# A change to a kernel

A Trainium2 kernel in raw Bass. Each change is traced through the code before it is run; then its result is given, and at the end why.

## The inputs

From the reference program:

~~~python
kernel_name = 'mk_adaln_d1_jaxref_r4_392f64'
~~~

The reference program's inputs, by name, type and shape:

~~~text
L0_attn_x: float32 [8, 512, 256]
L0_attn_gamma_h: float32 [256]
L0_attn_wq_h: float32 [256, 512]
L0_attn_wkv_h: float32 [256, 1024]
L0_attn_wo_h: float32 [512, 256]
L0_attn_ln_g: float32 [256]
L0_attn_ln_b: float32 [256]
L0_attn_wqkv_l: float32 [256, 1536]
L0_attn_wo_l: float32 [512, 256]
L0_attn_rt_q: float32 [256]
L0_attn_rt_kv: float32 [256]
L0_ffn_W_fc: float32 [1024, 256]
L0_ffn_W_proj: float32 [256, 1024]
L0_c: float32 [8, 256]
L0_wmod: float32 [256, 1536]
~~~

## The kernel

This version passes the check below. Parts that the changes do not touch are left out, as marked.

~~~python
from contextlib import ExitStack
import numpy as np
import concourse.bass as bass
from concourse import mybir
F32 = mybir.dt.float32
F32R = mybir.dt.float32r
BF16 = mybir.dt.bfloat16
I32 = mybir.dt.int32
ALU = mybir.AluOpType
ACT = mybir.ActivationFunctionType
AX = mybir.AxisListType
P = 128
B, N, D = 8, 512, 256
# ... lines 14 to 16 left out
SEL = 256
F = 4 * D
STEPS = 5
T = N // P
KD = D // P
PAIRS = H // 2
NW = N // W
FT = F // P
WF_HIGH = 3 * KD
LOW_PARTS = 3 * KD + 1
LIGHT = PAIRS * T
HEAVY = PAIRS * (SEL // P)
SLOTS = LIGHT + HEAVY
SCALE = DH ** -0.5
BANKS = 2
SLOT_UNITS = {
    0: [("HT", 0), ("K", 1), ("HT", 1)],
    1: [("V", 3), ("HO", 0)],
    2: [("HO", 1)],
    3: [("Q", 2)],
    4: [("K", 2), ("LO", 3)],
    5: [("Q", 3)],
    6: [("K", 3)],
    7: [("HV", 1)],
    8: [("HV", 0)],
    9: [("Z3", 0), ("Z3", 1), ("HQ", 0)],
    10: [("HK", 0), ("FC", 0)],
    11: [("FC", 1), ("SR", 0)],
    12: [("FC", 2), ("YA", 0)],
    13: [("FC", 3), ("YA", 1)],
    14: [("FC", 4), ("YA", 2), ("RK", 0), ("SR", 1)],
    15: [("FC", 5), ("YA", 3)],
    16: [("HQ", 1), ("FC", 6), ("YA", 4)],
    17: [("HK", 1), ("FC", 7), ("YA", 5)],
    18: [("YA", 6), ("ZT", 0), ("ZT", 1), ("RK", 1)],
    19: [("YA", 7), ("NQ", 0)],
    20: [("NK", 0), ("NV", 0)],
    21: [("LO", 0), ("NV", 1)],
    22: [("LO", 1), ("NQ", 1)],
    23: [("LO", 2), ("NV", 2)],
}
LAST_ORDER = [*range(LIGHT // 2), *range(LIGHT, SLOTS)] + [p * T + m for m in range(T) for p in (2, 3)]
LAST_UNITS = {
    0: [("HT", 0), ("K", 1), ("HT", 1)],
    1: [("V", 3), ("HO", 0), ("HO", 1)],
    2: [("HQ", 0)],
    3: [("HK", 0), ("LO", 3)],
    4: [("HV", 1)],
    5: [("HQ", 1)],
    6: [("HK", 1)],
    7: [("HV", 0)],
    8: [("Z3", 0), ("Z3", 1)],
    9: [("FC", 0), ("Q", 2)],
    10: [("FC", 1), ("K", 2)],
    11: [("FC", 2), ("YA", 0)],
    12: [("FC", 3), ("YA", 1)],
    13: [("Q", 3), ("FC", 4), ("YA", 2)],
    14: [("K", 3)],
    15: [("FC", 5), ("YA", 3)],
    16: [("FC", 6), ("YA", 4)],
    17: [("FC", 7), ("YA", 5)],
    18: [("HX", 0), ("HX", 1)],
    19: [("YA", 6), ("YA", 7)],
# ... lines 80 to 85 stand in the diff
EARLIER_UNITS = [(k, i) for k in ("HO", "Z3", "FC", "YA") for i in range(FT)] + [("LO", T - 1)]
PROJECTED_AHEAD = [("NQ", 1), ("NV", 0), ("NV", 1), ("NV", 2)]
def slot_units(slot, first, last):
    if last:
        return LAST_UNITS.get(slot, [])
    units = [u for u in SLOT_UNITS[slot] if not (first and u in EARLIER_UNITS)]
    return units + FIRST_UNITS.get(slot, []) if first else units
def slot_at(position, last):
    return LAST_ORDER[position] if last and 0 <= position < SLOTS else position % SLOTS
def iteration_units(first, last):
    return [u for s in range(SLOTS) for u in slot_units(s, first, last)]
SEGMENTS = {
    "setup": [("SC", 0), ("MB", 0), ("MC", 0)] + [("MR", i) for i in range(3)],
    "start": [("ZT", 0), ("ZT", 1), ("SR", 0), ("NQ", 0), ("NK", 0), ("RK", 0), ("NV", 0), ("SR", 1), ("NV", 1),
              ("NQ", 1), ("NV", 2), ("RK", 1)],
    "first": iteration_units(True, False),
    "loop": iteration_units(False, False),
    "last": iteration_units(False, True),
    "tail": [("LX", 2), ("LX", 3), ("Z3", 0), ("Z3", 1), ("FC", 0), ("FC", 1), ("FC", 2), ("YA", 0),
             ("Z3", 2), ("Z3", 3)]
            + [u for i in range(3, 2 * FT) for u in (("FC", i), ("YA", i - 2))]
            + [("YA", 2 * FT - 2), ("YA", 2 * FT - 1)],
}
BANKED = {s: [u for u in units if u[0] != "YA"] for s, units in SEGMENTS.items()}
# ... lines 110 to 130 left out
    bank, before = i % BANKS, i // BANKS
# ... lines 132 to 138 left out
def chunk_tokens(segment, i):
    if segment == "tail":
        half, f = divmod(i, FT)
        return f, slice(half * N // 2, (half + 1) * N // 2)
    return i, slice(0, N)
def norm_tokens(segment, i):
    half, k = divmod(i, KD)
    tiles = half_tiles(half if segment == "tail" else None)
    return k, tiles, slice(tiles.start * P, tiles.stop * P)
def half_tiles(half):
    return range(T) if half is None else range(half * T // 2, (half + 1) * T // 2)
def score_columns(s, part):
    if s >= LIGHT:
        return 0, SEL
    m = s % T
    return (W if m == 0 and part == 0 else 0), (2 * W if m == T - 1 and part == 1 else 3 * W)
def probs_columns(s, part):
    lo, hi = score_columns(s, part)
# ... lines 157 to 163 stand in the diff
        def sb(name, shape, dt=F32):
            return ctx.enter_context(nc.sbuf_tensor(name, shape, dt))
        def sem(name):
            return ctx.enter_context(nc.semaphore(name))
        mod_rows = nc.dram_tensor("mod_rows", [B, 4 * D], F32, kind="Internal").ap()
        sorted_rows = [nc.dram_tensor(f"sorted_rows{r}", [N, D], F32, kind="Internal").ap() for r in range(2)]
        routed_out = nc.dram_tensor("routed_out", [N, D], F32, kind="Internal").ap()
# ... lines 171 to 196 left out
        full = sb("full", [P, 2, N])
        xT = [sb(f"xT{i}", [P, KD, N], F32R) for i in range(2)]
# ... lines 199 to 204 left out
        tie = late[:, 1536:1792].bitcast(BF16).rearrange("p (t n) -> p t n", t=T)
        qT = sb("qT", [P, 2, N])
# ... lines 207 to 213 stand in the diff
        row_inv = sb("row_inv", [P, 3, 2])
        loT = sb("loT", [P, PAIRS, N])
# ... lines 216 to 224 left out
        lx = sb("lx", [P, T, D])
        gathered = hn
        x2 = sb("x2", [P, T, D])
# ... lines 228 to 248 stand in the diff
        mod_norm, mod_gate, gates, gates_abs = (v[0:B, i, :] for i in range(4))
        gates_sign = probsT[0:B, :]
        ps_scores = ctx.enter_context(nc.psum_tensor("ps_scores", [P, 2, 512], F32))
        ps_turned = ctx.enter_context(nc.psum_tensor("ps_turned", [P, 2, 512], F32))
        ps_pT = ps_turned[:, :, 0:SEL]
        ps_oT = ps_turned[:, :, SEL:SEL + P]
# ... lines 255 to 259 left out
        zeros_made = sem("zeros_made")
        zero_rows_stored = sem("zero_rows_stored")
# ... lines 262 to 269 left out
        wmlp_loaded = sem("wmlp_loaded")
# ... lines 271 to 277 left out
        low_made = sem("low_made")
# ... lines 279 to 301 left out
        xT_high = sem("xT_high")
        xT_low = sem("xT_low")
# ... lines 304 to 344 left out
            return wprojT[part][:, 2 * i:2 * i + 2, :].rearrange("p a n -> p (a n)")
        def low_made_of(segment, b, i):
            if segment != "tail":
# ... lines 348 to 354 stand in the diff
            return b - 1 if u == ("LO", T - 1) else b
        def x2_rows(n):
            return x2_last if n == B - 1 else x2
        def square_low(eng, segment, b, i):
            _, cols = chunk_tokens(segment, i)
            low, count = low_made_of(segment, b, i)
            squared, square = (hid_squared, hid_square[:, cols]) if low is hid_low else \
                (tail_squared, hid_square[:, N // 2:N])
            if segment == "tail" and i % 2 == 0:
                square = hid_square[:, 0:N // 2]
            wait_drained(eng, segment, b, ("FC", i))
            if segment == "tail" and i == 1:
                eng.wait_ge(hid_low, FT * (B - 1))
            elif segment == "tail" or i > 0:
# ... lines 369 to 375 left out
        def final(eng, n, half):
            sp2 = spikes[:, half, :].rearrange("p (t d) -> p t d", t=2)
            eng.wait_ge(gate_b_loaded, 16 * n + 16)
            eng.wait_ge(y_free, 2 * n + half + 3)
            eng.tensor_tensor(sp2, sp2, gate_b[:, :].unsqueeze(1).to_broadcast([P, 2, D]),
                              ALU.mult).then_inc(out_chain, 1)
            eng.wait_ge(out_chain, 2 * n + half + 1)
            eng.tensor_tensor(sp2, sp2, x2_rows(n)[:, 2 * half:2 * half + 2, :], ALU.add).then_inc(final_ready, 1)
# ... lines 384 to 387 left out
        def _(sp):
# ... lines 389 to 397 left out
                sp.dma_start(router[:, i, :], a.partition_broadcast(P)).then_inc(small_loaded, 16)
            load_wmod(slice(2 * D, 6 * D), wmod_rest_loaded)
# ... lines 400 to 413 stand in the diff
            sp.dma_start(raw_wkv[0], wkv_h[0:P, :]).then_inc(wr_loaded, 16)
            sp.wait_ge(mod_ready, 1)
# ... lines 416 to 418 left out
            def mod_row(n, first, last):
                row = mod_rows[n:n + 1, first * D:last * D] if isinstance(n, int) else \
                    mod_rows[bass.ds(n, 1), first * D:last * D]
# ... lines 422 to 425 left out
            def load_sorted(segment, n):
                sp.wait_ge(scattered, 128 * n + 128)
                seal_waits(sp)
                if segment != "start":
                    wait_drained(sp, segment, n - 1, ("HT", 1))
                for r in range(2):
                    sp.dma_start(routed[:, r, :, :], sorted_rows[r][N - SEL:N, :].rearrange(
# ... lines 433 to 437 left out
            def store_ho(segment, b, kind="HO"):
# ... lines 439 to 441 left out
                sp.dma_start(routed_out[N - SEL:N, :].rearrange("(t p) d -> p t d", p=P),
                             ho).then_inc(ho_stored, 16)
            def iteration(segment, b, first=False, last=False):
                if not last:
                    sp.wait_ge(xT_high, 2 * b + 2)
                    sp.dma_start(xa[:, :, :], batch(x, b + 1)).then_inc(x_loaded, 16)
                    sp.wait_ge(xT_low, 2 * b + 2)
                    sp.dma_start(mod_a[:, :, :].rearrange("p a d -> p (a d)"),
                                 mod_row(b + 1, 0, 2)).then_inc(mod_a_loaded, 16)
                if not first:
                    sp.wait_ge(final_ready, 2 * b - 1)
                    sp.dma_start(gate_b[:, :], mod_row(b - 1, 3, 4)).then_inc(gate_b_loaded, 16)
                    store_ho(segment, b)
                    wait_drained(sp, segment, b, ("LO", 3))
                sp.dma_start(gate_a[:, :], mod_row(b, 2, 3)).then_inc(gate_a_loaded, 16)
                if not first:
# ... lines 458 to 460 left out
                sp.dma_start(lx[:, :, :], batch(x, b)).then_inc(lx_loaded, 16)
# ... lines 462 to 464 left out
                    store_ho(segment, b, "HX")
                if not first:
# ... lines 467 to 472 stand in the diff
            iteration("last", B - 1, last=True)
            sp.wait_ge(final_ready, 2 * B - 1)
# ... lines 475 to 479 left out
        def _(pool):
# ... lines 481 to 485 left out
            pool.affine_select(out=ident[:, :], in_=ident[:, :], compare_op=ALU.not_equal, fill=1.0, base=0,
                               pattern=[[-1, P]], channel_multiplier=1).then_inc(consts_made, 1)
# ... lines 488 to 494 stand in the diff
                ts = slice(tiles.start, tiles.stop)
                pool.tensor_scalar(veps[:, i, ts], mv[:, i, ts, 1], 1e-5, 1.0, ALU.add, ALU.mult).then_inc(chain, 1)
                pool.wait_ge(chain, count)
                return pool.tensor_tensor(rstd[:, i, ts], veps[:, i, ts], neg_half[:, ts], ALU.pow)
            def rstd1(n):
# ... lines 500 to 502 left out
            def rstd2(n):
# ... lines 504 to 508 left out
                pool.tensor_tensor(musq[:, :], musq[:, :], mv[:, 1, :, 1], ALU.add).then_inc(pool_chain, 1)
# ... lines 510 to 514 left out
            def norm_rows(segment, n):
                pool.wait_ge(h1_ready, n + 1)
                if segment == "loop":
                    wait_drained(pool, segment, n - 1, ("Z3", 1))
# ... lines 519 to 523 left out
            def scatter(segment, n, r, t):
                if t == 0:
                    wait_drained(pool, segment, n - 1, ("RK", r))
                    pool.wait_ge(hn_ready, n + 1)
                    if not (isinstance(n, int) and n == 0):
                        pool.wait_ge(sorted_loaded, 32 * n)
                    seal_waits(pool)
                pool.indirect_dma_start(out=sorted_rows[r], out_offset=bass.IndirectOffsetOnAxis(
                    ap=rank[:, r, t:t + 1], axis=0), in_=hn[:, t, :], in_offset=None).then_inc(scattered, 16)
# ... lines 533 to 538 left out
            def gather(n, last, in_tail=False):
                pool.wait_ge(rank_saved, n + 1)
                pool.wait_ge(ho_stored, 16 * n + 16)
                if not last:
                    pool.wait_ge(scattered, 128 * n + 256)
                if in_tail:
                    wait_drained(pool, "last", n, ("Z3", 0), ("Z3", 1))
                seal_waits(pool)
                for t in range(T):
                    there = tail_gathered if in_tail and t >= T // 2 else rows_gathered
                    pool.indirect_dma_start(out=gathered[:, t, :], out_offset=None, in_=routed_out,
                                            in_offset=bass.IndirectOffsetOnAxis(ap=rank_kept[:, t:t + 1], axis=0)
                                            ).then_inc(there, 16)
            def rstd3(n, half=None):
                count = n + 1 + (half or 0)
                pool.wait_ge(mv3_ready, count)
                seal_waits(pool)
                rstd_of(2, pool_chain3, count, half_tiles(half)).then_inc(rstd3_ready, 1)
            def low_part(segment, b, k):
                wait_drained(pool, segment, b, ("ZT", k))
                pool.wait_ge(xT_high, 2 * b + k + 3)
                pool.tensor_tensor(xT[1][:, k, :], full[:, k, :], xT[0][:, k, :].bitcast(F32),
                                   ALU.subtract).then_inc(xT_low, 1)
            def add_x(segment, b, u):
# ... lines 563 to 567 left out
                pool.tensor_tensor(lx[:, t, :], lx[:, t, :], rows, ALU.add).then_inc(lx_ready, 1)
            def unit(segment, b, u):
                kind, i = u
                if kind == "FC":
                    if segment != "tail" or i % 2 == 0:
                        square_low(pool, segment, b, i)
                elif kind == "ZT":
                    low_part(segment, b, i)
                elif kind in ("LO", "LX"):
                    add_x(segment, b, u)
            def iteration(segment, b, first=False, last=False):
# ... lines 579 to 613 stand in the diff
                for t in range(T):
                    scatter("start", 0, r, t)
            iteration("first", 0, first=True)
# ... lines 617 to 619 left out
            rstd3(B - 1, 0)
            add_x("tail", B, ("LX", 2))
            add_x("tail", B, ("LX", 3))
            rstd3(B - 1, 1)
            for u in SEGMENTS["tail"]:
                if u[0] != "LX":
                    unit("tail", B, u)
            final(pool, B - 1, 0)
        @block.scalar
        def _(act):
# ... lines 630 to 641 left out
            def query(segment, b, unit):
                kind, i = unit
                ps, free = drain(segment, b, unit)
                dst = qT_r[:, 2 * i:2 * i + 2, :] if kind == "HQ" else qT[:, i % 2, :]
                src = ps[:, :].rearrange("p (a n) -> p a n", a=2) if kind == "HQ" else ps[:, :]
                act.activation(dst, src, ACT.Copy, scale=-SCALE).then_inc(free, 1)
            def unit(segment, b, u):
                kind, i = u
                if kind in ("Q", "NQ", "HQ"):
                    query(segment, b, u)
                elif kind in ("K", "NK"):
                    ps, free = drain(segment, b, u)
                    act.activation(kT[:, i % 2, :], ps[:, :], ACT.Copy).then_inc(free, 1)
                elif kind == "HK":
# ... lines 656 to 667 left out
                elif kind == "Z3":
                    ps, free = drain(segment, b, u)
                    n = b - 1
                    act.wait_ge(xT_low, 2 * B if segment == "tail" else 2 * b + 2)
                    if segment == "loop":
                        act.wait_ge(h1_ready, b + 2)
                    if segment == "tail":
# ... lines 675 to 679 left out
                elif kind in ("WF", "WP"):
                    ps, _ = drain(segment, b, u)
                    act.activation(mlp_weight(0, u), ps[:, :], ACT.Copy).then_inc(high_made, 1)
                elif kind == "SR":
# ... lines 684 to 687 left out
                elif kind == "HT":
                    ps, _ = drain(segment, b, u)
                    for k in range(KD):
                        ins = act.activation(hT[0][:, i, k, :], ps[:, k * SEL:(k + 1) * SEL], ACT.Identity,
                                             scale=gamma_cols[:, 1, k:k + 1])
                    ins.then_inc(hT_high, 1)
                elif kind == "FC":
# ... lines 695 to 698 left out
                    elif segment in ("last", "tail"):
# ... lines 700 to 703 left out
                    if i >= 2 or segment == "tail" or segment == "last":
# ... lines 705 to 709 left out
                act.activation(wq_r[0][:, k, :], raw_wq[:, k, :], ACT.Copy).then_inc(high_made, 1)
                act.activation(wkv_r[0][:, k, :], raw_wkv[k], ACT.Copy).then_inc(high_made, 1)
            def exp_step(n, s):
# ... lines 713 to 719 stand in the diff
                                         ps_scores[:, part, lo:hi], ACT.Exp,
                                         bias=row_min[:, n % 3, part:part + 1], scale=-1.0,
                                         accum_out=row_sum[:, n % 3, part:part + 1])
                ins.then_inc(exp_ready, 1)
            def normalize(n, s):
                act.wait_ge(inv_ready, n + 1)
                for part in range(2):
                    rows = probs[:, probs_buffer(n), probs_columns(s, part)]
                    ins = act.activation(rows, rows, ACT.Identity, scale=row_inv[:, n % 3, part:part + 1])
                ins.then_inc(probs_ready, 1)
            def copy_pT(n, s):
# ... lines 731 to 733 left out
                if s < LIGHT:
                    act.activation(probsT[:, 0:6 * W].rearrange("p (i c n) -> p c i n", i=3, c=2),
                                   ps_pT[:, :, 0:3 * W].rearrange("p c (i n) -> p c i n", i=3),
                                   ACT.Copy).then_inc(pT_copied, 1)
                else:
                    act.activation(probsT[:, :].rearrange("p (c n) -> p c n", c=2), ps_pT,
                                   ACT.Copy).then_inc(pT_copied, 1)
            def iteration(segment, b, first=False, last=False):
                for s in range(SLOTS):
                    n = SLOTS * b + s
                    if first and s in (1, 2):
                        routed_weights(s - 1)
                    if not (first and s == 0):
                        copy_pT(n - 1, slot_at(s - 1, last))
                    if not (last and s + 2 >= SLOTS):
                        exp_step(n + 2, slot_at(s + 2, last))
                    for u in slot_units(s, first, last):
                        unit(segment, b, u)
                    if not (last and s + 1 >= SLOTS):
                        normalize(n + 1, slot_at(s + 1, last))
            for u in SEGMENTS["start"]:
# ... lines 755 to 758 left out
            iteration("first", 0, first=True)
# ... lines 760 to 762 left out
            copy_pT(SLOTS * B - 1, LIGHT - 1)
            for u in SEGMENTS["tail"]:
                unit("tail", B, u)
        @block.tensor
        def _(pe):
# ... lines 768 to 779 left out
            def unit(segment, b, u):
                kind, i = u
                if kind == "YA":
                    project(segment, b, i)
                    return
                if segment == "first" and u in (("HV", 0), ("HV", 1)):
                    pe.wait_ge(low_made, LOW_PARTS)
                if segment == "first" and u == ("WF", 0):
                    pe.wait_ge(wmlp_loaded, 64)
                ps, full_bank = fill(segment, b, u)
                if kind in ("Q", "K", "NQ", "NK"):
                    if u == ("NQ", 0):
                        pe.wait_ge(xT_high, 2 * b + 4)
                        pe.wait_ge(xT_low, 2 * b + 4)
                    c0 = (0 if kind in ("Q", "NQ") else INNER) + i * P
                    ins = split_product(ps[:, :], lambda p, k, cc: wqkv[p][:, k, cc], slice(c0, c0 + P),
                                        lambda p, k, cc: xT[p][:, k, cc], slice(0, N))
                elif kind in ("V", "NV"):
                    ins = split_product(ps[:, :], lambda p, k, cc: xT[p][:, k, cc], slice(i * P, i * P + P),
                                        lambda p, k, cc: wqkv[p][:, k, cc], slice(2 * INNER, 3 * INNER))
                elif kind == "HT":
                    if i == 0:
                        pe.wait_ge(sorted_loaded, 32 * b + 32)
                    for k in range(KD):
                        for t in range(2):
                            ins = pe.transpose(ps[:, k * SEL + t * P:k * SEL + t * P + P],
                                               routed[:, i, t, k * P:k * P + P], ident[:, :])
                elif kind in ("HQ", "HK"):
                    r = 0 if kind == "HQ" else 1
                    if i == 0:
                        pe.wait_ge(hT_high, 2 * b + 1 + r)
                        if bank_use(segment, b, u)[0] != bank_use(segment, b, ("HT", r))[0]:
                            wait_drained(pe, segment, b, ("HT", r))
                    w = wq_r if kind == "HQ" else wkv_r
                    for j in range(2):
                        c0 = (2 * i + j) * P
                        ins = split_product(ps[:, j * SEL:(j + 1) * SEL], lambda p, k, cc: w[p][:, k, cc],
                                            slice(c0, c0 + P), lambda p, k, cc: hT[p][:, r, k, cc], slice(0, SEL))
                elif kind == "HV":
                    ins = split_product(ps[:, :], lambda p, k, cc: hT[p][:, 1, k, cc], slice(i * P, i * P + P),
                                        lambda p, k, cc: wkv_r[p][:, k, cc], slice(INNER, 2 * INNER))
                elif kind in ("LO", "LX"):
                    slots = SLOTS * light_batch(segment, b, u)
# ... lines 823 to 826 left out
                elif kind in ("HO", "HX"):
                    pe.wait_ge(oT_copied, SLOTS * b if kind == "HO" else SLOTS * b + LAST_ORDER.index(SLOTS - 1) + 1)
# ... lines 829 to 831 left out
                elif kind == "ZT":
# ... lines 833 to 835 left out
                elif kind == "Z3":
                    k, tiles, _ = norm_tokens(segment, i)
                    pe.wait_ge(z3_ready, b + (i // KD if segment == "tail" else 0))
                    for t in tiles:
                        ins = pe.transpose(ps[:, t * P:(t + 1) * P], gathered[:, t, k * P:(k + 1) * P], ident[:, :])
                elif kind == "WF":
# ... lines 842 to 887 left out
            def scores(segment, b, n, s):
# ... lines 889 to 891 left out
                if s < LIGHT:
                    p, m = divmod(s, T)
                    if s == 0:
                        wait_drained(pe, segment, b, ("NQ", 0), ("NK", 0))
                    if m == 0 and p == 1:
                        wait_drained(pe, segment, b, ("K", 1))
                    if m == 0 and p > 1:
                        wait_drained(pe, segment, b, ("Q", p), ("K", p))
# ... lines 900 to 906 left out
                else:
                    p, j = divmod(s - LIGHT, SEL // P)
                    if j == 0 and p % 2 == 0:
                        wait_drained(pe, segment, b, ("HQ", p // 2), ("HK", p // 2))
# ... lines 911 to 998 left out
            for u in SEGMENTS["start"]:
                if u == ("NQ", 0):
                    pe.wait_ge(low_made, KD)
# ... lines 1002 to 1016 left out
        def _(dve):
# ... lines 1018 to 1021 left out
            def stats1(n, tiles=range(T)):
                if tiles.start == 0:
                    dve.wait_ge(x_loaded, 16 * n + 16)
                for t in tiles:
                    ins = dve.bn_stats(bn6[:, 0, t, :], xa[:, t, :])
                if tiles.stop < T:
                    return
                ins.then_inc(ln_chain, 1)
                dve.wait_ge(ln_chain, 3 * n + 1)
                seal_waits(dve)
                for t in range(T):
                    ins = dve.bn_aggr(mv[:, 0, t, :], bn6[:, 0, t, :])
                ins.then_inc(mv1_ready, 1)
            def center(n, tiles=range(T)):
                if n == 0:
                    wait_drained(dve, "setup", 0, ("MB", 0))
                elif tiles.start == 0:
                    dve.wait_ge(mod_a_loaded, 16 * n)
                dve.wait_ge(mv1_ready, n + 1)
                for t in tiles:
                    ins = dve.scalar_tensor_tensor(out=xa[:, t, :], in0=xa[:, t, :], scalar=mv[:, 0, t, 0:1],
                                                   in1=mod_a[:, 0, :], op0=ALU.subtract, op1=ALU.mult)
                if tiles.stop == T:
                    ins.then_inc(ln_chain, 1)
            def modulate(n):
                dve.wait_ge(ln_chain, 3 * n + 2)
                dve.wait_ge(rstd1_ready, n + 1)
                for t in range(T):
                    ins = dve.scalar_tensor_tensor(out=h1[:, t, :], in0=xa[:, t, :], scalar=rstd[:, 0, t:t + 1],
                                                   in1=mod_a[:, 1, :], op0=ALU.mult, op1=ALU.add)
                ins.then_inc(h1_ready, 1)
            def stats2(n):
                dve.wait_ge(h1_ready, n + 1)
                for t in range(T):
                    ins = dve.bn_stats(bn6[:, 1, t, :], h1[:, t, :])
                ins.then_inc(ln_chain, 1)
                dve.wait_ge(ln_chain, 3 * n + 3)
                seal_waits(dve)
                for t in range(T):
                    ins = dve.bn_aggr(mv[:, 1, t, :], bn6[:, 1, t, :])
                ins.then_inc(mv2_ready, 1)
            def router_scores(n, r):
                if isinstance(n, int) and n == 0 and r == 0:
                    dve.wait_ge(small_loaded, 80)
                if r == 1:
                    dve.wait_ge(score_ready, 2 * n + 1)
                for t in range(T):
                    ins = dve.tensor_tensor_reduce(products[:, t, :], h1[:, t, :], router[:, r, :], 1.0, 0.0,
                                                   ALU.mult, ALU.add, score[:, r, t:t + 1])
                ins.then_inc(score_ready, 1)
            def second_norm(n):
                dve.wait_ge(mv2_ready, n + 1)
                dve.wait_ge(rstd2_ready, n + 1)
                for t in range(T):
                    ins = dve.tensor_scalar(xa[:, t, :], h1[:, t, :], mv[:, 1, t, 0:1], rstd[:, 1, t:t + 1],
                                            ALU.subtract, ALU.mult)
                ins.then_inc(z_ready, 1)
            def compare(segment, n, r, tiles=range(T)):
                if tiles.start == 0:
                    wait_drained(dve, segment, n - 1, ("SR", r))
                    if r == 1:
                        wait_drained(dve, segment, n - 1, ("RK", 0))
                    dve.wait_ge(score_ready, 2 * n + r + 1)
                for j in tiles:
                    s = score[:, r, j:j + 1]
                    e = (j + 1) * P
                    dve.tensor_scalar(greater[:, j, 0:e], score_row[:, 0:e], s, None, ALU.is_gt)
                    if j < T - 1:
                        dve.tensor_scalar(greater[:, j, e:N], score_row[:, e:N], s, None, ALU.is_ge)
                    ins = dve.scalar_tensor_tensor(out=tie[:, j, :], in0=score_row[:, j * P:e], scalar=s,
                                                   in1=later[:, :], op0=ALU.is_equal, op1=ALU.mult)
                if tiles.stop == T:
                    ins.then_inc(compared, 1)
# ... lines 1095 to 1104 left out
            def add_rows(n, half=None):
                dve.wait_ge(lx_ready, T * n + half_tiles(half).stop)
                if half is None:
                    dve.wait_ge(rows_gathered, 64 * n + 64)
                elif half == 0:
                    dve.wait_ge(rows_gathered, 64 * n + 32)
                else:
                    dve.wait_ge(tail_gathered, 32)
                if half is None:
                    dve.wait_ge(final_ready, 2 * n + 1)
                ts = slice(half_tiles(half).start, half_tiles(half).stop)
                dve.tensor_tensor(x2_rows(n)[:, ts, :], lx[:, ts, :], gathered[:, ts, :], ALU.add).then_inc(x2_ready, 1)
            def stats3(n, half=None, tiles=None):
                count = n + 1 + (half or 0)
                tiles = tiles or half_tiles(half)
                if tiles.start == half_tiles(half).start:
                    dve.wait_ge(x2_ready, count)
                for t in tiles:
                    ins = dve.bn_stats(bn6[:, 2, t, :], x2_rows(n)[:, t, :])
                if tiles.stop < half_tiles(half).stop:
                    return
                ins.then_inc(d_chain, 1)
                dve.wait_ge(d_chain, count)
                seal_waits(dve)
                for t in half_tiles(half):
                    ins = dve.bn_aggr(mv[:, 2, t, :], bn6[:, 2, t, :])
                ins.then_inc(mv3_ready, 1)
            def third_norm(n, half=None):
                count = n + 1 + (half or 0)
                dve.wait_ge(mv3_ready, count)
                dve.wait_ge(rstd3_ready, count)
                for t in half_tiles(half):
                    ins = dve.tensor_scalar(gathered[:, t, :], x2_rows(n)[:, t, :], mv[:, 2, t, 0:1], rstd[:, 2, t:t + 1],
                                            ALU.subtract, ALU.mult)
                ins.then_inc(z3_ready, 1)
            def neuron(b, half, step, chunks=FT):
                n = b - 1
                done = 2 * (STEPS - 1) * n + (STEPS - 1) * half
                yh = ps_y[half][:, :]
                spk = spikes[:, half, :]
                if step == 1:
                    dve.wait_ge(hid_used, FT * n + chunks)
                    dve.wait_ge(out_stored, 32 * n + 16)
                    dve.tensor_scalar(spk, yh, THRESHOLDS[0], None, ALU.is_gt).then_inc(lif_chain, 1)
                    return
                dve.wait_ge(lif_chain, done + step - 1)
                dve.scalar_tensor_tensor(out=spk, in0=yh, scalar=THRESHOLDS[step - 1], in1=spk, op0=ALU.is_gt,
                                         op1=ALU.add).then_inc(y_free if step == STEPS else lif_chain, 1)
# ... lines 1153 to 1166 left out
            def copy_out(n, s):
                dve.wait_ge(oT_ready, n + 1)
                dve.wait_ge(pT_copied, min(n + 2, SLOTS * B))
                dst, (p, m) = (loT, divmod(s, T)) if s < LIGHT else (hoT, divmod(s - LIGHT, SEL // P))
                dve.tensor_reduce(dst[:, p, m * P:(m + 1) * P], ps_oT.rearrange("p g n -> p n g"), AX.X,
                                  ALU.add).then_inc(oT_copied, 1)
            def unit(segment, b, u):
# ... lines 1174 to 1179 left out
                elif kind in ("V", "NV", "HV"):
# ... lines 1181 to 1184 left out
                elif kind == "HT":
                    ps, free = drain(segment, b, u)
                    dve.wait_ge(hT_high, 2 * b + i + 1)
                    for k in range(KD):
                        ins = dve.scalar_tensor_tensor(
                            out=hT[1][:, i, k, :], in0=ps[:, k * SEL:(k + 1) * SEL], scalar=gamma_cols[:, 1, k:k + 1],
                            in1=hT[0][:, i, k, :].bitcast(F32), op0=ALU.mult, op1=ALU.subtract)
                    ins.then_inc(free, 1)
                elif kind == "RK":
# ... lines 1194 to 1197 left out
                elif kind in ("LO", "LX"):
# ... lines 1199 to 1201 left out
                    if kind == "LO" and i >= 2:
# ... lines 1203 to 1205 left out
                elif kind in ("HO", "HX"):
# ... lines 1207 to 1210 left out
                elif kind in ("ZT", "Z3"):
                    high_part(segment, b, u)
            def routed_weights(k):
                dve.wait_ge(high_made, KD + 1 + 2 * k)
                dve.tensor_tensor(wq_r[1][:, k, :], raw_wq[:, k, :], wq_r[0][:, k, :].bitcast(F32),
                                  ALU.subtract).then_inc(low_made, 1)
# ... lines 1217 to 1265 stand in the diff
                    if first and s in (2, 3):
                        routed_weights(s - 2)
                    if not (last and s + 1 >= SLOTS):
                        invert(n + 1, slot_at(s + 1, last))
                    if not (last and s + 2 >= SLOTS):
                        minimum(n + 2, slot_at(s + 2, last))
                    if not (first and s < 2):
                        copy_out(n - 2, slot_at(s - 2, last))
                    for u in slot_units(s, first, last):
                        unit(segment, b, u)
                    stages(segment, b, s, first, last)
            step = [0]
            def link(ins):
                step[0] += 1
                ins.then_inc(setup_chain, 1)
                dve.wait_ge(setup_chain, step[0])
            dve.wait_ge(exp_c, 1)
            link(dve.tensor_scalar(silu[:, 1, :], silu[:, 1, :], 1.0, None, ALU.add))
# ... lines 1284 to 1291 left out
            stats1(0)
            ps, free = drain("setup", 0, ("MB", 0))
            dve.tensor_copy(mod_a[:, 1, :], ps[:, 0:D])
            dve.tensor_scalar(mod_a[:, 0, :], ps[:, D:2 * D], 1.0, None, ALU.add).then_inc(free, 1)
            center(0)
            modulate(0)
            stats2(0)
            router_scores(0, 0)
# ... lines 1300 to 1302 left out
            dve.tensor_scalar(scale_b[:, :, :], cols[:, KD:2 * KD, :], 1.0, None, ALU.add).then_inc(free, 1)
            second_norm(0)
            for k in range(KD):
                dve.wait_ge(high_made, k + 1)
                dve.tensor_tensor(wqkv[1][:, k, :], raw_wqkv[k], wqkv[0][:, k, :].bitcast(F32),
                                  ALU.subtract).then_inc(low_made, 1)
            router_scores(0, 1)
            ps, free = drain("setup", 0, ("MR", 0))
            dve.tensor_copy(mod_norm[:, D:2 * D], ps[0:B, 0:D])
            dve.tensor_scalar(mod_norm[:, 0:D], ps[0:B, D:2 * D], 1.0, None, ALU.add).then_inc(free, 1)
# ... lines 1313 to 1316 left out
            high_part("start", -1, ("ZT", 0))
            high_part("start", -1, ("ZT", 1))
# ... lines 1319 to 1324 stand in the diff
            dve.tensor_scalar(mod_gate[:, D:2 * D], mod_gate[:, D:2 * D], 1.0 / STEPS, None,
                              ALU.mult).then_inc(mod_ready, 1)
            dve.tensor_scalar(gamma_cols[:, 1, :], gamma_cols[:, 0, :], float(D) ** 0.5, None,
                              ALU.mult).then_inc(low_made, 1)
            compare("start", 0, 0)
            unit("start", -1, ("RK", 0))
            unit("start", -1, ("NV", 0))
            unit("start", -1, ("NV", 1))
            compare("start", 0, 1)
            unit("start", -1, ("NV", 2))
            unit("start", -1, ("RK", 1))
# ... lines 1336 to 1338 left out
            iteration("first", 0, first=True)
# ... lines 1340 to 1342 left out
            add_rows(B - 1, 0)
            stats3(B - 1, 0)
            copy_out(SLOTS * B - 2, slot_at(SLOTS - 2, True))
            unit("tail", B, ("LX", 2))
            third_norm(B - 1, 0)
            copy_out(SLOTS * B - 1, slot_at(SLOTS - 1, True))
            unit("tail", B, ("LX", 3))
            add_rows(B - 1, 1)
            stats3(B - 1, 1)
            for i in range(KD):
                high_part("tail", B, ("Z3", i))
            for i in range(1, FT, 2):
                square_low(dve, "tail", B, i)
                if i == 1:
                    third_norm(B - 1, 1)
                    for j in range(KD, 2 * KD):
                        high_part("tail", B, ("Z3", j))
            for s in range(1, STEPS):
                square_low(dve, "tail", B, FT + 2 * s - 1)
                neuron(B, 0, s)
            neuron(B, 0, STEPS)
            for s in range(1, STEPS + 1):
                neuron(B, 1, s, 2 * FT)
            dve.wait_ge(final_ready, 2 * B)
            final(dve, B - 1, 1)
# ... lines 1368 to 1384 left out
~~~

## The check

Each version is built for the chip and then run in the instruction-level simulator with its race detector on. The run must end, and the outputs must be finite and agree with the reference within bounds. A version can fail by a data race, a semaphore race, a deadlock, NaN or inf, wrong values, a read of memory that it has not written, or a refusal by the build. The simulator fills memory that was never written with NaN and refuses most reads of bytes that still belong to an earlier tile.

## Change 1, to the kernel above

~~~diff
--- before.py
+++ after.py
@@ -80,6 +80,38 @@
     20: [("LX", 0)],
     22: [("LX", 1)],
 }
+TILE_HALVES = {"a": range(T // 2), "b": range(T // 2, T)}
+ROW_STAGES = {
+    1: ["stats1a"],
+    2: ["stats1b"],
+    3: ["center_a"],
+    4: ["center_b"],
+    5: ["modulate"],
+    6: ["add", "stats3a"],
+    7: ["stats3b"],
+    8: ["norm3"],
+    10: ["stats2", "router0"],
+    11: ["router1"],
+    12: ["compare0a"],
+    13: ["compare0b"],
+    14: ["norm2"],
+    15: ["compare1a"],
+    16: ["compare1b"],
+    20: ["y01", "y02"],
+    21: ["y03", "y04"],
+    22: ["y05", "y11", "y12"],
+    23: ["y13", "y14", "y15"],
+}
+LAST_ROWS = {
+    6: ["add", "stats3a", "stats3b"],
+    7: ["norm3"],
+    20: ["y01", "y02", "y03"],
+    21: ["y04", "y05", "y11"],
+    22: ["y12", "y13"],
+    23: ["y14", "y15"],
+}
+POOL_SLOTS = {"rstd1": 3, "gather": 3, "rstd3": 7, "rstd2": 10, "norm_rows": 11, "scatter0": 15, "scatter1": 18}
+LAST_POOL_SLOTS = {"gather": 3, "rstd3": 6, "tail_gather": 19}
 FIRST_UNITS = {8: [("WF", 0)], 9: [("WF", 1)], 10: [("WF", 2)], 11: [("WF", 3), ("WP", 0)], 12: [("WP", 1)],
                13: [("WP", 2), ("WP", 3)]}
 FIRST_WEIGHTS = [u for units in FIRST_UNITS.values() for u in units]
@@ -157,7 +189,7 @@
     first = part * SEL if s >= LIGHT else (1 - part) * 3 * W
     return slice(first + lo, first + hi)
 def probs_buffer(n):
-    return n % (T + 1)
+    return n % 3
 def adaln_block_kernel(nc, x, gamma_h, wq_h, wkv_h, wo_h, ln_g, ln_b, wqkv_l, wo_l, rt_q, rt_kv,
                        w_fc, w_proj, c, wmod, out):
     with ExitStack() as ctx:
@@ -207,7 +239,7 @@
         kT = sb("kT", [P, 2, N])
         v = sb("v", [P, T, INNER])
         v_r = sb("v_r", [P, SEL // P, INNER])
-        probs = sb("probs", [P, T + 1, 2 * SEL])
+        probs = sb("probs", [P, 3, 2 * SEL])
         probsT = sb("probsT", [P, 512])
         row_min = sb("row_min", [P, 3, 2])
         row_sum = sb("row_sum", [P, 3, 2])
@@ -228,21 +260,20 @@
         x2_last = h1
         lg_last = xa
         hT = [sb(f"hT{i}", [P, 2, KD, SEL], F32R) for i in range(2)]
-        hT_whole = [t[:, :, :, :].rearrange("p r k n -> p (r k n)").rearrange("p (k n) -> p k n", k=KD) for t in hT]
         hid = sb("hid", [P, 3, N])
         hid_parts = [sb(f"hid_parts{i}", [P, 2, N], F32R) for i in range(2)]
         hid_relu = hid[:, 0:2, :]
         lg = hid[:, 0, :].rearrange("p (a d) -> p a d", a=2)
         hid_square = hid[:, 2, :]
         spikes = sb("spikes", [P, 2, 2 * D])
-        membrane = sb("membrane", [P, 2, 2 * D])
+        h2_parts = [sb(f"h2_parts{i}", [P, KD, N], F32R) for i in range(2)]
         raw_wmod = [loT[:, 0:3, :].rearrange("p t n -> p (t n)"), late[:, 0:1536]]
         raw_wqkv = [hid[:, :, :].rearrange("p t n -> p (t n)"),
                     probs[:, 0:3, :].rearrange("p a n -> p (a n)")]
         raw_wq = loT[:, 2:4, :]
         raw_wkv = [hid[:, 0:2, :].rearrange("p t n -> p (t n)"), v_r[:, :, :].rearrange("p t n -> p (t n)")]
         raw_wfc = [x2[:, :, :], spikes[:, :, :].rearrange("p a n -> p (a n)").rearrange("p (t d) -> p t d", t=T)]
-        raw_wproj = [membrane[:, :, :].rearrange("p a n -> p (a n)"), lx[:, :, :].rearrange("p a n -> p (a n)")]
+        raw_wproj = [hid[:, 0:2, :].rearrange("p t n -> p (t n)"), lx[:, :, :].rearrange("p a n -> p (a n)")]
         silu = hn[0:B, 0:3, :]
         siluT = sb("siluT", [P, KD, B])
         silu_first = h1[:, 0, :].rearrange("p (k n) -> p k n", k=KD)
@@ -348,7 +379,7 @@
                 return hid_low, FT * (b - 1) + i + 1
             return (tail_low, i // 2 + 1) if i % 2 else (hid_low, FT * (B - 1) + i // 2 + 1)
         def h2T(segment):
-            return hT_whole if segment == "last" else xT
+            return xT if segment == "tail" else h2_parts
         def light_batch(segment, b, u):
             if u[0] == "LX":
                 return B - 1
@@ -400,14 +431,14 @@
             sp.dma_start(raw_wkv[1], wkv_h[P:2 * P, :]).then_inc(wr_loaded, 16)
             sp.wait_ge(zeros_made, 1)
             sp.dma_start(routed_out[0:SEL, :].rearrange("(p r) d -> p (r d)", p=P),
-                         probs[:, T, :]).then_inc(zero_rows_stored, 16)
+                         probsT[:, :]).then_inc(zero_rows_stored, 16)
             sp.dma_start(wo_light[:, :, :], wo_l.rearrange("(t p) n -> p t n", p=P)).then_inc(wo_loaded, 16)
             sp.dma_start(wo_heavy[:, :, :], wo_h.rearrange("(t p) n -> p t n", p=P)).then_inc(wo_loaded, 16)
             for i in range(2):
                 sp.dma_start(raw_wfc[i],
                              w_fc[i * 512:(i + 1) * 512, :].rearrange("(t p) d -> p t d", p=P)
                              ).then_inc(wmlp_loaded, 16)
-                sp.dma_start(raw_wproj[i], w_proj[i * P:(i + 1) * P, :]).then_inc(wmlp_loaded, 16)
+            sp.dma_start(raw_wproj[1], w_proj[P:2 * P, :]).then_inc(wmlp_loaded, 16)
             wait_drained(sp, "setup", 0, ("MR", 2))
             sp.dma_start(raw_wq, wq_h.rearrange("(k p) n -> p k n", p=P)).then_inc(wr_loaded, 16)
             sp.wait_ge(low_made, KD)
@@ -467,6 +498,8 @@
                     store(b - 1, 0)
                     store(b - 1, 1)
             load_sorted("start", 0)
+            sp.wait_ge(low_made, LOW_PARTS)
+            sp.dma_start(raw_wproj[0], w_proj[0:P, :]).then_inc(wmlp_loaded, 16)
             iteration("first", 0, first=True)
             for b in range(1, B - 1):
                 iteration("loop", b)
@@ -488,7 +521,7 @@
             pool.affine_select(out=later[:, :], in_=later[:, :], compare_op=ALU.is_gt, fill=0.0, base=0,
                                pattern=[[1, P]], channel_multiplier=-1).then_inc(consts_made, 1)
             pool.memset(veps[:, :, :], 1.0).then_inc(final_ready, 1)
-            pool.memset(probs[:, T - 1:T + 1, :], 0.0).then_inc(zeros_made, 1)
+            pool.memset(probsT[:, :], 0.0).then_inc(zeros_made, 1)
             pool.wait_ge(consts_made, 6)
             pool.wait_ge(final_ready, 1)
             def rstd_of(i, chain, count, tiles=range(T)):
@@ -579,35 +612,32 @@
                 for s in range(SLOTS):
                     for u in slot_units(s, first, last):
                         unit(segment, b, u)
-                    if not last and s == 3:
+                    at = LAST_POOL_SLOTS if last else POOL_SLOTS
+                    if not last and s == at["rstd1"]:
                         rstd1(b + 1)
-                    if not first:
-                        if s == 3:
-                            gather(b - 1, last)
-                        if s == (6 if last else 7):
-                            rstd3(b - 1)
-                        if last and s == 19:
-                            gather(b, True, in_tail=True)
-                        if s == 23:
-                            final(pool, b - 1, 0)
-                    if s == 3:
+                    if not first and s == at["gather"]:
+                        gather(b - 1, last)
+                    if not first and s == at["rstd3"]:
+                        rstd3(b - 1)
+                    if last and s == at["tail_gather"]:
+                        gather(b, True, in_tail=True)
+                    if s == at["gather"]:
                         save_rank(b)
                     if not last:
-                        if s == 10:
+                        if s == at["rstd2"]:
                             rstd2(b + 1)
-                        if s == 11:
+                        if s == at["norm_rows"]:
                             norm_rows(segment, b + 1)
-                        if 15 <= s < 15 + T:
-                            scatter(segment, b + 1, 0, s - 15)
-                        if 18 <= s < 18 + T:
-                            scatter(segment, b + 1, 1, s - 18)
+                        for r in range(2):
+                            if at[f"scatter{r}"] <= s < at[f"scatter{r}"] + T:
+                                scatter(segment, b + 1, r, s - at[f"scatter{r}"])
+                    if not first and s == SLOTS - 1:
+                        final(pool, b - 1, 0)
                 if not first:
                     final(pool, b - 1, 1)
             rstd1(0)
             rstd2(0)
             norm_rows("start", 0)
-            pool.wait_ge(low_made, KD)
-            pool.memset(probs[:, 0, :], 0.0).then_inc(zeros_made, 1)
             for k in range(KD):
                 low_part("start", -1, k)
             for r in range(2):
@@ -713,7 +743,7 @@
                 act.wait_ge(min_ready, n + 1)
                 if isinstance(n, int) and n == 0:
                     act.wait_ge(zero_rows_stored, 16)
-                    act.wait_ge(zeros_made, 2)
+                    act.wait_ge(low_made, KD)
                 for part in range(2):
                     lo, hi = score_columns(s, part)
                     ins = act.activation(probs[:, probs_buffer(n), probs_columns(s, part)],
@@ -1217,49 +1247,30 @@
                 dve.wait_ge(high_made, KD + 2 + 2 * k)
                 dve.tensor_tensor(wkv_r[1][:, k, :], raw_wkv[k], wkv_r[0][:, k, :].bitcast(F32),
                                   ALU.subtract).then_inc(low_made, 1)
-            NEURON = {20: [(0, 1), (0, 2)], 21: [(0, 3), (0, 4)], 22: [(0, 5), (1, 1), (1, 2)],
-                      23: [(1, 3), (1, 4), (1, 5)]}
-            LAST_NEURON = {20: [(0, 1), (0, 2), (0, 3)], 21: [(0, 4), (0, 5), (1, 1)], 22: [(1, 2), (1, 3)],
-                           23: [(1, 4), (1, 5)]}
             def stages(segment, b, s, first, last):
-                if last:
-                    if s == 6:
+                for name in (LAST_ROWS if last else ROW_STAGES).get(s, []):
+                    if name == "add" and not first:
                         add_rows(b - 1)
-                        stats3(b - 1)
-                    if s == 7:
+                    elif name in ("stats3a", "stats3b") and not first:
+                        stats3(b - 1, tiles=TILE_HALVES[name[-1]])
+                    elif name == "norm3" and not first:
                         third_norm(b - 1)
-                    for half, step in LAST_NEURON.get(s, []):
-                        neuron(b, half, step)
-                    return
-                if not first:
-                    if s == 6:
-                        add_rows(b - 1)
-                        stats3(b - 1, tiles=range(1))
-                    if s == 7:
-                        stats3(b - 1, tiles=range(1, T))
-                    if s == 8:
-                        third_norm(b - 1)
-                    for half, step in NEURON.get(s, []):
-                        neuron(b, half, step)
-                if s == 1:
-                    stats1(b + 1, range(2))
-                if s == 2:
-                    stats1(b + 1, range(2, T))
-                if s in (3, 4):
-                    center(b + 1, range(2 * (s - 3), 2 * (s - 2)))
-                if s == 5:
-                    modulate(b + 1)
-                if s == 10:
-                    stats2(b + 1)
-                    router_scores(b + 1, 0)
-                if s == 11:
-                    router_scores(b + 1, 1)
-                if s in (12, 13):
-                    compare(segment, b + 1, 0, range(2 * (s - 12), 2 * (s - 11)))
-                if s == 14:
-                    second_norm(b + 1)
-                if s in (15, 16):
-                    compare(segment, b + 1, 1, range(2 * (s - 15), 2 * (s - 14)))
+                    elif name[0] == "y" and not first:
+                        neuron(b, int(name[1]), int(name[2]))
+                    elif name in ("stats1a", "stats1b"):
+                        stats1(b + 1, TILE_HALVES[name[-1]])
+                    elif name in ("center_a", "center_b"):
+                        center(b + 1, TILE_HALVES[name[-1]])
+                    elif name == "modulate":
+                        modulate(b + 1)
+                    elif name == "stats2":
+                        stats2(b + 1)
+                    elif name in ("router0", "router1"):
+                        router_scores(b + 1, int(name[-1]))
+                    elif name in ("compare0a", "compare0b", "compare1a", "compare1b"):
+                        compare(segment, b + 1, int(name[7]), TILE_HALVES[name[-1]])
+                    elif name == "norm2":
+                        second_norm(b + 1)
             def iteration(segment, b, first=False, last=False):
                 for s in range(SLOTS):
                     n = SLOTS * b + s
@@ -1319,6 +1330,7 @@
             wait_drained(dve, "setup", 0, ("MR", 1), ("MR", 2))
             link(dve.scalar_tensor_tensor(out=gates_abs, in0=gates, scalar=-1.0, in1=gates, op0=ALU.mult, op1=ALU.max))
             link(dve.tensor_scalar(gates_abs, gates_abs, 0.25, None, ALU.max))
+            dve.wait_ge(zero_rows_stored, 16)
             link(dve.tensor_scalar(gates_sign, gates, 0.0, 2.0, ALU.is_ge, ALU.mult))
             link(dve.scalar_tensor_tensor(out=mod_gate, in0=gates_sign, scalar=-1.0, in1=gates_abs,
                                           op0=ALU.add, op1=ALU.mult))
~~~

### Trace

**Step 1, the hunks.**
- Tables `TILE_HALVES`, `ROW_STAGES`, `LAST_ROWS`, `POOL_SLOTS` and `LAST_POOL_SLOTS` are added.
- `probs_buffer` goes from `n % 5` to `n % 3`; `probs` from 5 to 3 buffers of 512 fp32.
- `hT_whole` and `membrane` go; `h2_parts` (two of [P, 2, 512] F32R) comes; `raw_wproj[0]` moves to `hid[:, 0:2, :]`.
- `h2T` returns `xT` in the tail and `h2_parts` elsewhere.
- The zero rows are stored from `probsT`. The load of `raw_wproj[0]` moves to after `load_sorted("start", 0)`, behind `sp.wait_ge(low_made, LOW_PARTS)`.
- Pool: the memset goes to `probsT`; its schedule reads the tables; the wait on `low_made` and the second memset go.
- ACT: `zeros_made` 2 becomes `low_made` KD.
- DVE: `stages` reads the tables; a wait on `zero_rows_stored` comes before `gates_sign`.

**Step 2, space.** Per partition, `probs` gives back 2·512·4 = 4096 bytes and `membrane` 2·512·4 = 4096. `h2_parts` takes 2·2·512·4 = 8192. The net is zero, so space does not change.

**Step 3, three probs buffers.** Can `exp_step(n + 2)` overwrite rows still being transposed? In ACT's `iteration`, `copy_pT(n - 1)` comes before `exp_step(n + 2)`, and (n + 2) % 3 = (n − 1) % 3. Slot 1 reuses buffer 0 for n = 3 after `copy_pT(0)`. A middle trip, n = 13, reuses buffer 0 for 15 after `copy_pT(12)`. The last, n = 189, writes 191 (buffer 2) after `copy_pT(188)`. `copy_pT` takes data that exist only once the transposes of n − 1 are done; its wait is on left-out lines. `row_min` and `row_sum` already turn over three.

**Step 4, unwritten edge columns.** For m = 0, part 0 skips W columns; for m = 3, part 1 skips the last W. Buffer 0 is no longer zeroed. Are bytes read that nobody wrote? `raw_wqkv[1]` covers `probs[:, 0:3, :]`, which is now the whole tensor, so every byte holds finite weights. In the old code n = 7 used buffer 2 with the columns that n = 2 had left, which were not zero, so zeros were not what made the edges right. This closes.

**Step 5, probs against the raw weights.** ACT's n = 0 step waits `low_made` ≥ 2. DVE's two `wqkv[1]` subtractions make those two, and the second is the last DVE read of `raw_wqkv[1]`. ACT's own reads come before them through `high_made`. This is ordered.

**Step 6, probsT.** Pool's memset is followed by `zeros_made` 1, SP's wait, the DMA of 128·512 = 65,536 elements (256 rows of 256), and `zero_rows_stored` 16. DVE writes `gates_sign` only after `dve.wait_ge(zero_rows_stored, 16)`, and ACT's first `copy_pT` comes after its own wait on the same semaphore. Could the DVE wait block SP? SP issues that DMA before `wait_drained(sp, "setup", 0, ("MR", 2))`, and DVE's new wait stands after its MR drains. No cycle shows here.

**Step 7, Pool's removed wait.** `low_part("start", -1, k)` still waits for `xT_high` ≥ k + 1. DVE makes those in `high_part`, issued after its `low_made` subtractions. The Trainium skill's PSUM page calls the VectorE queue strict FIFO. The memset was the only printed user of the removed wait.

**Step 8, Pool's schedule.** For the loop the slots are rstd1 3, gather 3, rstd3 7, rstd2 10, norm_rows 11, scatters 15 to 18 and 18 to 21, final 23. For the last: gather 3, rstd3 6, tail_gather 19. These equal the old constants. `LAST_POOL_SLOTS` has no `rstd1`, but `not last and` is evaluated first. At slot 3, rstd1, gather and save_rank keep their order.

**Step 9, DVE's schedule.** Slots 1 to 8, 10 to 16 and 20 to 23 map to the same calls. The old split of `stats3` was 1 + 3 tiles; it is now 2 + 2. With range(0, 2), stop 2 < 4 returns early; range(2, 4) goes on to `bn_aggr`. `int("compare0a"[7])` is 0 and `int("y05"[2])` is 5. In the first iteration "stats1a" at slot 1 has no `first` guard, as before.

**Step 10, the moved load.** SP now runs:
`load_sorted("start", 0)`
`sp.wait_ge(low_made, LOW_PARTS)`
`sp.dma_start(raw_wproj[0], ...)`
`iteration("first", 0, first=True)`
LOW_PARTS = 3·2 + 1 = 7. Who makes seven? DVE: two in the `wqkv[1]` loop, one with `gamma_cols`, two in `routed_weights(0)`, two in `routed_weights(1)`. The last four stand under `if first and s in (2, 3)`, inside DVE's first iteration. Entering slot 1 the count is 3; after slot 2 it would be 5; after slot 3, 7.

**Step 11, can DVE reach slot 3?** Slot 1 of `ROW_STAGES` is "stats1a", which calls `stats1(b + 1, TILE_HALVES["a"])` with b = 0. `tiles.start == 0` holds, so DVE runs `dve.wait_ge(x_loaded, 16 * n + 16)` with n = 1, that is 32.
The setup load of batch 0 makes 16, which `stats1(0)` waits for. The next 16 come from `sp.dma_start(xa[:, :, :], batch(x, b + 1)).then_inc(x_loaded, 16)` in SP's `iteration("first", 0)`, behind `sp.wait_ge(xT_high, 2)`. That iteration now stands after the wait for 7 on SP's queue.
So SP waits for `low_made` 7, which needs DVE's slots 2 and 3; DVE waits in slot 1 for `x_loaded` 32, which needs SP beyond its wait. Neither moves.

**Step 12, could another load fill x_loaded?** Could a left-out setup line load batch 1 early? `xa` is one buffer: batch 0 is centred in it, and `second_norm(0)` then rewrites it. The printed load of batch 1 waits for `xT_high` ≥ 2, after the turn of `xa` has been drained. Iteration b adds 16 for batch b + 1, which matches 16·n + 16 with only one load before. An extra load would also let later `stats1` calls pass a batch early.
Could other instructions raise `low_made` to 7? PE waits for LOW_PARTS before HV in slots 7 and 8, which fits exactly the seven found. MLP weight units begin at slot 8, beyond the block. The cycle stands.

**Step 13, the other places of the moved load.** Were it issued, `hid[:, 0:2, :]` would be free of `raw_wqkv[0]` and `raw_wkv[0]`, because count 7 follows DVE's last reads and those follow ACT's. The wait is right for the memory and wrong for its place on the queue. `wmlp_loaded` would still reach 64 with four DMAs, as PE's WF 0 expects. `h2_parts` is first written by a Z3 unit in a later iteration, never reached.

**Step 14, weighing.** The cycle SP → `low_made` 7 → DVE slot 3 → DVE slot 1 → `x_loaded` 32 → SP holds on every schedule and is met early in batch 0. Nothing printed before it shows a race: the `probsT` and `probs` reuses are ordered by `zero_rows_stored` and `low_made`. The forecast is a deadlock between SP and DVE in slot 1 of the first iteration.

Verdict before the run: it deadlocks (chance of passing: 3 in 100).

### Result

The version deadlocked.

~~~text
DeadlockException: Deadlock detected!
simulate(): machine quiescent with 30 timeline(s) still parked — deadlock:
  core 0 I-12786: parked on SemWait { wait: SyncWait { sync_type: semaphore, id: 107, ant_name: Some("x_loaded"), wait_mode: sem_ge_imm, wait_value: Some(32), wait_reg: None }, receive_overhead_ns: 7 }
  core 0 I-1614: parked on SemWait { wait: SyncWait { sync_type: semaphore, id: 125, ant_name: Some("min_ready"), wait_mode: sem_ge_imm, wait_value: Some(5), wait_reg: None }, receive_overhead_ns: 8 }
[cut]
~~~

## Trying a fix

Steps 10 and 11 found this: `x_loaded` 32 is DVE's slot 1 wait, and `min_ready` 5 fits ACT's `exp_step(4)` in slot 2. The list is cut. SP must issue both batch 1 loads before waiting, yet load `raw_wproj[0]` ahead of left-out lines and `lx`.

~~~diff
--- before.py
+++ after.py
@@ -485,4 +485,7 @@
                     store_ho(segment, b)
                     wait_drained(sp, segment, b, ("LO", 3))
+                if first:
+                    sp.wait_ge(low_made, LOW_PARTS)
+                    sp.dma_start(raw_wproj[0], w_proj[0:P, :]).then_inc(wmlp_loaded, 16)
                 sp.dma_start(gate_a[:, :], mod_row(b, 2, 3)).then_inc(gate_a_loaded, 16)
                 if not first:
@@ -499,6 +502,4 @@
                     store(b - 1, 1)
             load_sorted("start", 0)
-            sp.wait_ge(low_made, LOW_PARTS)
-            sp.dma_start(raw_wproj[0], w_proj[0:P, :]).then_inc(wmlp_loaded, 16)
             iteration("first", 0, first=True)
             for b in range(1, B - 1):
~~~

DVE gets `x_loaded` 32 and reaches count 7 at the start of slot 3, before it needs `mod_a`. SP then brings `wmlp_loaded` to 64, ahead of PE's slot 8. The wait still protects `hid`. The remaining risk is a race the deadlock hid, chiefly on `h2_parts`, whose reuse rests partly on left-out waits; the delayed `gate_a` load is first needed much later. A pass is more likely than not. Chance of passing: 84 in 100.

The patched version passed the check.

The run confirms that the cycle is gone and that the whole patched version meets the check; it was not run on a chip. The patch cures the fault and keeps the wait that guards `hid`. In batch 0 the `gate_a` and `lx` loads now queue behind that wait. "SP must issue both batch 1 loads before waiting" is false: only the `xa` load had to come first, since `routed_weights(1)` precedes `center_a` in slot 3. That `gate_a` is first needed much later rests on left-out lines. No run tested the `h2_parts` reuse alone.

## Why change 1 failed

The rule is that a wait on an issuing engine's queue also holds every load behind it. If the engine that must raise the count first needs one of those loads, no schedule frees either. Before the change `raw_wproj[0]` lay in `membrane`, memory of its own, and was loaded during setup without waiting for the routed weights. A chip would hang too: the Trainium skill's page on debugging hangs lists unsatisfiable semaphore waits as a cause.

The trace in hindsight. The trace's forecast was right, and steps 10 and 11 decided it. Step 3's end (189 writes 191 after `copy_pT(188)`), step 8's slots and step 13's 64 from four DMAs recount correctly.

Step 3 leaned on left-out waits of `copy_pT`, step 12 on unseen setup loads, and step 13's first write of `h2_parts` on the unseen `high_part`. The deadlock settles step 12's doubt: no other load brought `x_loaded` to 32. The patched version's pass covers the three `probs` buffers, the `probsT` zeroing and `h2_parts` together in the simulator, but no run tested one of them alone.

To carry over. When a DMA and its wait are moved on an issuing engine's queue, list what is queued behind the wait, and check that the engine which must raise that count does not first need anything on that list, directly or through another engine.
